# A change to a kernel

A Trainium2 kernel in Tile for eight cores. Each change is traced through the code before it is run; then its result is given, and at the end why.

## The inputs

From the reference program:

~~~python
kernel_name = 'mk_adaln_d1_jaxref_r8_4a8789'
_drawn_inputs = setup_float32
def setup_float32(seed: int=0):
    np.random.seed(seed)
    _w = jnp.asarray
    def _L0_attn_setup():
        import jax, jax.numpy as jnp
        import numpy as np
        N_HEAD = 16
        key = jax.random.key(0)
        k1, k2, k3 = jax.random.split(key, 3)
        B, T, C = (4, 256, 256)
        x = jax.random.normal(k1, (B, T, C), dtype=jnp.float32)
        w_attn = jax.random.normal(k2, (C, 3 * C), dtype=jnp.float32) * (1.0 / np.sqrt(C))
        b_attn = jnp.zeros((3 * C,), dtype=jnp.float32)
        w_proj = jax.random.normal(k3, (C, C), dtype=jnp.float32) * (1.0 / np.sqrt(C))
        b_proj = jnp.zeros((C,), dtype=jnp.float32)
        return {'x': x, 'w_attn': w_attn, 'b_attn': b_attn, 'w_proj': w_proj, 'b_proj': b_proj}
    _L0_attn_in = _L0_attn_setup()
    def _L0_ffn_setup():
        import jax, jax.numpy as jnp
        import numpy as np
        GROUP_SIZE = 64
        def ternary_quant(w_fp32, g=GROUP_SIZE):
            w = w_fp32.astype(jnp.bfloat16)
            w_g = w.reshape(-1, g)
            scale = jnp.clip(jnp.mean(jnp.abs(w_g), axis=-1, keepdims=True), 1e-08, None)
            q = jnp.clip(jnp.round(w_g / scale), -1, 1)
            w_hat = (q * scale).reshape(w.shape)
            return w + jax.lax.stop_gradient(w_hat - w)
        def rms_norm(x):
            eps = jnp.finfo(x.dtype).eps.astype(jnp.float32)
            xf = x.astype(jnp.float32)
            inv = jax.lax.rsqrt(jnp.mean(xf * xf, axis=-1, keepdims=True) + eps)
            return (xf * inv).astype(x.dtype)
        key = jax.random.key(0)
        k1, k2, k3 = jax.random.split(key, 3)
        B, S, D = (2, 256, 256)
        H = 4 * D
        x = jax.random.normal(k1, (B, S, D), dtype=jnp.float32).astype(jnp.bfloat16)
        w_gate_up = jax.random.normal(k2, (2 * H, D), dtype=jnp.float32) * 0.02
        w_proj = jax.random.normal(k3, (D, H), dtype=jnp.float32) * 0.02
        return {'x': x, 'w_gate_up': w_gate_up, 'w_proj': w_proj}
    _L0_ffn_in = _L0_ffn_setup()
    _L0_c = _w((lambda *s: np.random.randn(*s).astype(np.float32) * 0.05)(4, 256))
    _L0_wmod = _w((lambda *s: np.random.randn(*s).astype(np.float32) * 0.05)(256, 6 * 256) * 256 ** (-0.5))
    _d = {'L0_attn_x': _L0_attn_in['x'], 'L0_attn_w_attn': _L0_attn_in['w_attn'], 'L0_attn_b_attn': _L0_attn_in['b_attn'], 'L0_attn_w_proj': _L0_attn_in['w_proj'], 'L0_attn_b_proj': _L0_attn_in['b_proj'], 'L0_ffn_w_gate_up': _L0_ffn_in['w_gate_up'], 'L0_ffn_w_proj': _L0_ffn_in['w_proj'], 'L0_c': _L0_c, 'L0_wmod': _L0_wmod}
    _x0 = _d['L0_attn_x']
    _d['L0_attn_x'] = jax.random.normal(jax.random.fold_in(jax.random.key(0), 1), (4, 256, 256), dtype=_x0.dtype)
    del _x0
    return _d
def setup_float32(seed=0):
    import zlib
    import numpy as np
    out = dict(_drawn_inputs(seed))
    spreads = {'L0_attn_b_attn': (0.0, 0.293), 'L0_attn_b_proj': (0.0, 0.303)}
    factors = {}
    for name, (base, spread) in spreads.items():
        noise = np.random.default_rng([zlib.crc32(name.encode()), seed]).standard_normal(out[name].shape)
        drawn = base * np.exp(spread * noise) if base else spread * noise
        out[name] = jnp.asarray(drawn.astype(out[name].dtype))
    for name, factor in factors.items():
        out[name] = (out[name] * factor).astype(out[name].dtype)
    return out
def setup_inputs():
    return {k: jnp.asarray(v).astype(jnp.bfloat16) for k, v in setup_float32(0).items()}
~~~

## The kernel

This version passes the check below.

~~~python
import numpy as np
import concourse.bass as bass
from concourse import mybir
BF = mybir.dt.bfloat16
F32 = mybir.dt.float32
ACT = mybir.ActivationFunctionType
ALU = mybir.AluOpType
AX = mybir.AxisListType
ET = mybir.EngineType
NEG = -1.0e30
MAGIC = 12582912.0
def input_shard_spec():
    b = ("core_a", "core_b")
    r = ("core_a", "core_b", "hbm")
    return {
        "L0_attn_x": (b, None, None),
        "L0_c": (b, None),
        "L0_ffn_w_gate_up": (r, None),
        "L0_ffn_w_proj": (None, r),
    }
def _consts():
    import ml_dtypes
    c = np.zeros((2, 128, 640), np.float32)
    k = np.arange(128)
    for h in range(2):
        tok = 2 * np.arange(128) + h
        for t in range(2):
            c[h, :, t * 128:(t + 1) * 128] = (t * 128 + k)[:, None] == tok[None, :]
        lo = np.where(k[None, :] <= tok[:64, None], 0.0, NEG)
        hi = np.where(128 + k[None, :] <= tok[64:, None], 0.0, NEG)
        c[h, :, 256:384] = np.concatenate([lo, lo])
        c[h, :, 384:512] = np.concatenate([hi, hi])
        c[h, :, 512:576] = lo.T
        c[h, :, 576:640] = hi.T
    return c.astype(ml_dtypes.bfloat16)
def kernel(tc, ins, outs):
    nc = tc.nc
    V, S, G, T, SP = nc.vector, nc.scalar, nc.gpsimd, nc.tensor, nc.sync
    cdram = nc.inline_tensor(_consts(), name="kconst")
    groups = [list(range(8))]
    with (
        tc.sbuf_pool(name="sb", bufs=1) as sb,
        tc.psum_pool(name="ps", bufs=1) as ps,
        tc.manual_schedule(engines={ET.PE, ET.Activation, ET.DVE, ET.Pool, ET.SP}),
    ):
        def bank(name, tag, shape=(128, 512), dt=F32):
            return ps.tile(list(shape), dt, name=name, tag=tag, bufs={"s1": 4, "s2": 3, "y": 1}[tag])
        LNEXP = "natural_log_exp_and_others"
        S.preload_act_table_set(LNEXP)
        xt = sb.tile([128, 2, 256], BF, name="xt")
        SP.dma_start(out=xt[:], in_=ins["L0_attn_x"][0].rearrange("(t p) n -> p t n", p=128))
        ct = sb.tile([128, 2], BF, name="ct")
        S.dma_start(out=ct[:], in_=ins["L0_c"][0, :].rearrange("(p k) -> p k", k=2))
        wmod = sb.tile([128, 2, 1536], BF, name="wmod")
        wm = ins["L0_wmod"].rearrange("(p k) n -> p k n", k=2)
        S.dma_start(out=wmod[:, :, 0:512], in_=wm[:, :, 0:512])
        wa = sb.tile([128, 2, 768], BF, name="wa")
        pid = SP.partition_id()
        h = SP.snap(pid % 2)
        sel = sb.tile([128, 256], BF, name="sel")
        cd = cdram[bass.ds(h, 1), :, :].rearrange("a p f -> p (a f)")
        SP.dma_start(out=sel[:], in_=cd[:, 0:256])
        SP.dma_start(out=wa[:], in_=ins["L0_attn_w_attn"].rearrange("(k p) n -> p k n", p=128))
        bz = sb.tile([128, 128], BF, name="bz")
        V.memset(bz[:], 0.0)
        S.dma_start(out=bz[0:6, :], in_=ins["L0_attn_b_attn"].rearrange("(a n) -> a n", a=6))
        SP.dma_start(out=bz[6:8, :], in_=ins["L0_attn_b_proj"].rearrange("(a n) -> a n", a=2))
        wf = sb.tile([128, 768], BF, name="wf")
        SP.dma_start(
            out=wf[:, 0:512].rearrange("p (k n) -> p k n", k=2),
            in_=ins["L0_ffn_w_gate_up"].rearrange("(k p) n -> p k n", p=128),
        )
        SP.dma_start(
            out=wf[:, 512:768].rearrange("p (k n) -> p k n", k=2),
            in_=ins["L0_ffn_w_proj"].rearrange("(k p) n -> p k n", p=128),
        )
        km = sb.tile([128, 384], BF, name="km")
        SP.dma_start(out=km[:], in_=cd[:, 256:640])
        m1lo, m1hi = km[:, 0:128], km[:, 128:256]
        SP.dma_start(out=wmod[:, :, 512:1536], in_=wm[:, :, 512:1536])
        wp = sb.tile([128, 2, 256], BF, name="wp")
        SP.dma_start(out=wp[:], in_=ins["L0_attn_w_proj"].rearrange("(k p) n -> p k n", p=128))
        ones = sb.tile([128, 512], BF, name="ones")
        V.memset(ones[:], 1.0)
        vaug = sb.tile([128, 2, 16, 17], BF, name="vaug")
        V.memset(vaug[:], 1.0)
        eps1 = sb.tile([128, 1], F32, name="eps1")
        V.memset(eps1[:], 1e-5)
        eps2 = sb.tile([128, 1], F32, name="eps2")
        V.memset(eps2[:], float(np.finfo(np.float32).eps))
        ident = sb.tile([128, 128], BF, name="ident")
        G.memset(ident[:], 1.0)
        G.affine_select(out=ident[:], in_=ident[:], pattern=[[1, 128]], base=0, channel_multiplier=-1,
                        compare_op=ALU.is_equal, fill=0.0)
        hm = sb.tile([128, 8, 64], BF, name="hm")
        G.memset(hm[:], 1.0)
        G.affine_select(out=hm[:], in_=hm[:], pattern=[[-16, 8], [0, 64]], base=0, channel_multiplier=1,
                        compare_op=ALU.is_ge, fill=0.0)
        G.affine_select(out=hm[:], in_=hm[:], pattern=[[16, 8], [0, 64]], base=15, channel_multiplier=-1,
                        compare_op=ALU.is_ge, fill=0.0)
        pT = sb.tile([128, 4, 4, 2, 2, 64], BF, name="pT")
        G.memset(pT[:, :, :, 1, 0, :], 0.0)
        warm = bank("warm", "y")
        def fill(n, w=128, bk=None):
            for _ in range(n):
                T.matmul((bk or warm)[:, 0:w], lhsT=ones[:, 0:128], rhs=ones[:, 0:w], start=True, stop=True)
        fill(8, 512)
        w3 = wf[:].rearrange("p (g n) -> p g n", n=64)
        asum = sb.tile([128, 12], F32, name="asum")
        scl = sb.tile([128, 12], BF, name="scl")
        rcp = sb.tile([128, 12], F32, name="rcp")
        u_ = sb.tile([128, 12, 64], F32, name="u_")
        qt = sb.tile([128, 12, 64], BF, name="qt")
        wq = sb.tile([128, 768], BF, name="wq")
        def quant_a(g0_, g1_):
            V.tensor_reduce(out=asum[:, g0_:g1_], in_=w3[:, g0_:g1_], axis=AX.X, op=ALU.add, apply_absolute_value=True)
        def quant_s1():
            V.tensor_scalar(out=scl[:], in0=asum[:], scalar1=1.0 / 64, scalar2=1e-8, op0=ALU.mult, op1=ALU.max)
        def quant_s2():
            V.tensor_scalar(out=rcp[:], in0=scl[:], scalar1=257.0 / 256.0, scalar2=None, op0=ALU.mult)
        def quant_s3():
            V.reciprocal(out=rcp[:], in_=rcp[:])
            G.tensor_tensor(out=u_[:], in0=w3, in1=rcp[:].unsqueeze(2).to_broadcast([128, 12, 64]), op=ALU.mult)
        def quant_b():
            V.tensor_scalar(out=u_[:], in0=u_[:], scalar1=MAGIC, scalar2=-MAGIC, op0=ALU.add, op1=ALU.add)
            V.tensor_scalar(out=qt[:], in0=u_[:], scalar1=1.0, scalar2=-1.0, op0=ALU.min, op1=ALU.max)
            G.tensor_tensor(out=wq[:].rearrange("p (g n) -> p g n", n=64), in0=qt[:],
                            in1=scl[:].unsqueeze(2).to_broadcast([128, 12, 64]), op=ALU.mult)
        hn = sb.tile([128, 2, 256], BF, name="hn")
        st = sb.tile([128, 2, 6], F32, name="st")
        mv = sb.tile([128, 2, 2], F32, name="mv")
        lv = sb.tile([128, 2], F32, name="lv")
        rs = sb.tile([128, 2], F32, name="rs")
        cc_ = sb.tile([128, 2], F32, name="cc_")
        sg_ = sb.tile([128, 3, 2], F32, name="sg_")
        sc = sb.tile([128, 2], BF, name="sc")
        for t in range(2):
            V.bn_stats(out=st[:, t, :], in_=xt[:, t, :])
        for t in range(2):
            V.bn_aggr(out=mv[:, t, :], in_=st[:, t, :])
        V.tensor_scalar(out=cc_[:], in0=ct[:], scalar1=-80.0, scalar2=None, op0=ALU.max)
        S.activation(out=lv[:], in_=mv[:, :, 1], func=ACT.Ln, bias=eps1[:])
        S.activation(out=rs[:], in_=lv[:], func=ACT.Exp, scale=-0.5)
        S.activation(out=sg_[:, 0], in_=cc_[:], func=ACT.Exp, scale=-1.0)
        S.activation(out=sg_[:, 1], in_=sg_[:, 0], func=ACT.Ln, bias=1.0)
        S.activation(out=sg_[:, 2], in_=sg_[:, 1], func=ACT.Exp, scale=-1.0)
        for t in range(2):
            V.tensor_scalar(out=hn[:, t, :], in0=xt[:, t, :], scalar1=mv[:, t, 0:1], scalar2=rs[:, t:t + 1],
                            op0=ALU.subtract, op1=ALU.mult)
        V.tensor_tensor(out=sc[:], in0=sg_[:, 2], in1=ct[:], op=ALU.mult)
        def modcols(mps, which, col):
            for cb in range(2):
                for k in range(2):
                    o = which * 256 + cb * 128
                    T.matmul(mps[:, col + cb:col + cb + 1], lhsT=wmod[:, k, o:o + 128], rhs=sc[:, k:k + 1],
                             start=(k == 0), stop=(k == 1))
        mc = sb.tile([128, 12], F32, name="mc")
        mps = bank("mps", "s2", (128, 4))
        hT = sb.tile([128, 2, 384], BF, name="hT")
        tps = [bank("tp%d" % cb, "s2", (128, 384)) for cb in range(2)]
        for t in range(2):
            for cb in range(2):
                T.matmul(tps[cb][:, t * 128:(t + 1) * 128], lhsT=hn[:, t, cb * 128:(cb + 1) * 128], rhs=ident[:],
                         start=(t == 0), stop=False)
                T.matmul(tps[cb][:, 256:384], lhsT=hn[:, t, cb * 128:(cb + 1) * 128], rhs=sel[:, t * 128:(t + 1) * 128],
                         start=False, stop=(t == 1))
            if t == 0:
                modcols(mps, 0, 0)
                modcols(mps, 1, 2)
                V.tensor_copy(out=mc[:, 0:2], in_=mps[:, 0:2])
                V.tensor_scalar(out=mc[:, 2:4], in0=mps[:, 2:4], scalar1=1.0, scalar2=None, op0=ALU.add)
        V.tensor_scalar(out=hT[:, 0, :], in0=tps[0][:], scalar1=mc[:, 2:3], scalar2=mc[:, 0:1], op0=ALU.mult, op1=ALU.add)
        S.activation(out=hT[:, 1, :], in_=tps[1][:], func=ACT.Identity, scale=mc[:, 3:4], bias=mc[:, 1:2])
        bps = bank("bps", "s1", (128, 8))
        T.matmul(bps[:], lhsT=bz[:], rhs=ident[:, 0:8], start=True, stop=True)
        V.tensor_copy(out=mc[:, 4:12], in_=bps[:])
        bvc = sb.tile([128, 2], BF, name="bvc")
        S.copy(out=bvc[:], in_=bps[:, 4:6])
        qT = sb.tile([128, 2, 2, 64], BF, name="qT")
        kT = sb.tile([128, 2, 256], BF, name="kT")
        qe = sb.tile([128, 2, 2, 8, 64], BF, name="qe")
        def qmm(out, J):
            for cb in range(2):
                T.matmul(out, lhsT=wa[:, cb, J * 128:(J + 1) * 128], rhs=hT[:, cb, 256:384], start=(cb == 0), stop=(cb == 1))
        def kmm(out, J):
            for cb in range(2):
                T.matmul(out, lhsT=wa[:, cb, 256 + J * 128:256 + (J + 1) * 128], rhs=hT[:, cb, 0:256], start=(cb == 0), stop=(cb == 1))
        qp0 = bank("qp0", "s1", (128, 2, 64))
        kp0 = bank("kp0", "s1", (128, 256))
        qk1 = bank("qk1", "s1", (128, 384))
        qmm(qp0[:], 0)
        kmm(kp0[:], 0)
        qmm(qk1[:, 0:128], 1)
        kmm(qk1[:, 128:384], 1)
        quant_a(0, 12)
        S.activation(out=qT[:, 0], in_=qp0[:], func=ACT.Identity, bias=mc[:, 4:5])
        S.activation(out=kT[:, 0, :], in_=kp0[:], func=ACT.Identity, bias=mc[:, 6:7])
        S.activation(out=qT[:, 1], in_=qk1[:, 0:128].rearrange("p (c q) -> p c q", c=2), func=ACT.Identity, bias=mc[:, 5:6])
        S.activation(out=kT[:, 1, :], in_=qk1[:, 128:384], func=ACT.Identity, bias=mc[:, 7:8])
        def expand(J, c):
            V.tensor_tensor(out=qe[:, J, c], in0=qT[:, J, c].unsqueeze(1).to_broadcast([128, 8, 64]), in1=hm[:], op=ALU.mult)
        expand(0, 1)
        quant_s1()
        expand(0, 0)
        quant_s2()
        expand(1, 1)
        quant_s3()
        vp = bank("vp", "s2", (128, 2, 256))
        def vmm(t):
            for cb in range(2):
                T.matmul(vp[:, t, :], lhsT=hT[:, cb, t * 128:(t + 1) * 128], rhs=wa[:, cb, 512:768], start=(cb == 0), stop=False)
            for cb in range(2):
                T.matmul(vp[:, t, cb * 128:(cb + 1) * 128], lhsT=bvc[:, cb:cb + 1].to_broadcast([128, 128]), rhs=ident[:],
                         start=False, stop=(cb == 1))
        vmm(0)
        nm = sb.tile([128, 4, 2, 2], BF, name="nm")
        def pass1(u):
            J, i0 = u // 2, 4 * (u % 2)
            hi = bank("hi%d" % u, "s1", (128, 2, 256))
            for p in range(2):
                T.matmul(hi[:, p, :], lhsT=qe[:, J, 1, i0 + 2 * p:i0 + 2 * p + 2, :].rearrange("p a b -> p (a b)"),
                         rhs=kT[:, J, :], start=(p == 0), stop=False)
            T.matmul(hi[:, :, 128:256], lhsT=ident[:], rhs=m1hi.unsqueeze(1).to_broadcast([128, 2, 128]), start=False, stop=True)
            lo = bank("lo%d" % u, "s1", (128, 2, 128))
            for p in range(2):
                T.matmul(lo[:, p, :], lhsT=qe[:, J, 0, i0 + 2 * p:i0 + 2 * p + 2, :].rearrange("p a b -> p (a b)"),
                         rhs=kT[:, J, 0:128], start=(p == 0), stop=False)
            T.matmul(lo[:], lhsT=ident[:], rhs=m1lo.unsqueeze(1).to_broadcast([128, 2, 128]), start=False, stop=True)
            with nc.allow_low_precision(reason="row max rounded to bf16, used alike in numerator and denominator"):
                V.tensor_reduce(out=nm[:, u, 1, :], in_=hi[:], axis=AX.X, op=ALU.max, negate=True)
                V.tensor_reduce(out=nm[:, u, 0, :], in_=lo[:], axis=AX.X, op=ALU.max, negate=True)
        nmk = sb.tile([128, 4, 2, 2, 128], BF, name="nmk")
        def maxmask(u, c, e):
            e.tensor_tensor(out=nmk[:, u, c], in0=(m1hi if c else m1lo).unsqueeze(1).to_broadcast([128, 2, 128]),
                            in1=nm[:, u, c, :].unsqueeze(2).to_broadcast([128, 2, 128]), op=ALU.add)
        def pass2(u):
            J, i0 = u // 2, 4 * (u % 2)
            b1 = bank("b1%d" % u, "s2", (128, 4, 64))
            T.matmul(b1[:], lhsT=kT[:, J, 128:256], rhs=qe[:, J, 1, i0:i0 + 4, :], start=True, stop=False)
            b0 = bank("b0%d" % u, "s2", (128, 2, 4, 64))
            T.matmul(b0[:], lhsT=kT[:, J, 0:128], rhs=qe[:, J, :, i0:i0 + 4, :], start=True, stop=False)
            for p in range(2):
                T.matmul(b1[:, 2 * p:2 * p + 2, :], lhsT=nmk[:, u, 1, p, :], rhs=ident[:], start=False, stop=(p == 1))
            S.activation(out=pT[:, u, :, 1, 1, :], in_=b1[:], func=ACT.Exp, scale=0.25)
            for p in range(2):
                T.matmul(b0[:, 1, 2 * p:2 * p + 2, :], lhsT=nm[:, u, 1, p:p + 1].to_broadcast([128, 128]), rhs=ident[:],
                         start=False, stop=False)
            for p in range(2):
                T.matmul(b0[:, 0, 2 * p:2 * p + 2, :], lhsT=nmk[:, u, 0, p, :], rhs=ident[:], start=False, stop=(p == 1))
            S.activation(out=pT[:, u, :, 0].rearrange("k i c q -> k c i q"), in_=b0[:], func=ACT.Exp, scale=0.25)
        def pv(u, yp):
            for i in range(4):
                hd = 4 * u + i
                for t in range(2):
                    T.matmul(yp[:, hd % 8, :], lhsT=pT[:, u, i, t].rearrange("k c q -> k (c q)"), rhs=vaug[:, t, hd, :],
                             start=(t == 0), stop=(t == 1))
        wmine = sb.tile([128, 768], BF, name="wmine")
        wall = sb.tile([128, 8, 512], BF, name="wall")
        wlp = sb.tile([128, 8, 256], BF, name="wlp")
        def quant_t():
            wtp = bank("wtp", "s1", (128, 2, 256), BF)
            for rb in range(2):
                for db in range(2):
                    T.transpose(wtp[:, db, rb * 128:(rb + 1) * 128], wq[:, rb * 256 + db * 128:rb * 256 + (db + 1) * 128], ident[:])
            wtq = bank("wtq", "s1", (128, 256), BF)
            for cb in range(2):
                T.transpose(wtq[:, cb * 128:(cb + 1) * 128], wq[:, 512 + cb * 128:512 + (cb + 1) * 128], ident[:])
            V.tensor_copy(out=wmine[:, 0:512], in_=wtp[:].rearrange("p a b -> p (a b)"))
            S.copy(out=wmine[:, 512:768], in_=wtq[:])
        def gather_w():
            with tc.collective(replica_groups=groups, shared_outs=[wall[:], wlp[:]], sems=2) as cc:
                incs = [cc.remote_dma_broadcast_einops(dst[:], src, remote_sem=sem, repeat="R p f -> S p R f")
                        for dst, src, sem in ((wall, wmine[:, 0:512], cc.sems[0]), (wlp, wmine[:, 512:768], cc.sems[1]))]
                for dst, sem, inc in zip((wall, wlp), cc.sems, incs):
                    cc.wait_inc(sem, inc, acquire=[dst[:]])
        mc2 = sb.tile([128, 4], F32, name="mc2")
        g0 = sb.tile([128, 4], F32, name="g0")
        gm = sb.tile([128, 4], F32, name="gm")
        gs = sb.tile([128, 4], F32, name="gs")
        gc = sb.tile([128, 4], BF, name="gc")
        bpg = sb.tile([128, 2], BF, name="bpg")
        grow = sb.tile([128, 512], BF, name="grow")
        wpg = sb.tile([128, 2, 256], BF, name="wpg")
        state = {}
        def gates_a():
            mps2 = bank("mps2", "s2", (128, 8))
            modcols(mps2, 3, 0)
            modcols(mps2, 4, 2)
            modcols(mps2, 2, 4)
            modcols(mps2, 5, 6)
            state["mps2"] = mps2
        def gates_b():
            mps2 = state["mps2"]
            S.copy(out=mc2[:, 0:2], in_=mps2[:, 0:2])
            S.activation(out=mc2[:, 2:4], in_=mps2[:, 2:4], func=ACT.Identity, bias=1.0)
            S.copy(out=g0[:], in_=mps2[:, 4:8])
            G.tensor_scalar(out=gs[:], in0=g0[:], scalar1=0.0, scalar2=0.5, op0=ALU.is_ge, op1=ALU.subtract)
            G.tensor_tensor(out=gm[:], in0=gs[:], in1=g0[:], op=ALU.mult)
            G.tensor_scalar(out=gm[:], in0=gm[:], scalar1=4.0, scalar2=0.5, op0=ALU.mult, op1=ALU.max)
            G.tensor_tensor(out=gc[:], in0=gm[:], in1=gs[:], op=ALU.mult)
            G.tensor_tensor(out=bpg[:], in0=mc[:, 10:12], in1=gc[:, 0:2], op=ALU.mult)
        def gates_c():
            gps = bank("gps", "s2")
            for i in range(4):
                T.matmul(gps[:, i * 128:(i + 1) * 128], lhsT=gc[:, i:i + 1].to_broadcast([128, 128]), rhs=ident[:],
                         start=True, stop=True)
            S.copy(out=grow[:], in_=gps[:])
        def gates_d():
            V.tensor_tensor(out=wpg[:], in0=wp[:], in1=grow[:, 0:256].unsqueeze(1).to_broadcast([128, 2, 256]), op=ALU.mult)
        pass1(0)
        vmm(1)
        S.copy(out=vaug[:, :, :, 0:16], in_=vp[:].rearrange("p t (h d) -> p t h d", d=16))
        maxmask(0, 1, V)
        maxmask(0, 0, V)
        expand(1, 0)
        pass1(1)
        maxmask(1, 1, V)
        gates_a()
        ypa = bank("ypa", "y", (128, 8, 17))
        pass2(0)
        maxmask(1, 0, G)
        gates_b()
        pass1(2)
        maxmask(2, 1, V)
        pass2(1)
        maxmask(2, 0, G)
        pv(0, ypa)
        quant_b()
        pass1(3)
        maxmask(3, 1, V)
        maxmask(3, 0, V)
        gates_c()
        pass2(2)
        gates_d()
        pv(1, ypa)
        yn = sb.tile([128, 256], BF, name="yn")
        yT = sb.tile([128, 2, 128], BF, name="yT")
        rc = sb.tile([128, 2, 8], F32, name="rc")
        def norm(half, yp):
            V.reciprocal(out=rc[:, half, :], in_=yp[:, :, 16])
            V.tensor_tensor(out=yn[:, half * 128:(half + 1) * 128].rearrange("p (h d) -> p h d", d=16), in0=yp[:, :, 0:16],
                            in1=rc[:, half, :].unsqueeze(2).to_broadcast([128, 8, 16]), op=ALU.mult)
        def ytrans(half):
            ytp = bank("ytp%d" % half, "s2", (128, 128), BF)
            T.transpose(ytp[:], yn[:, half * 128:(half + 1) * 128], ident[:])
            V.tensor_copy(out=yT[:, half], in_=ytp[:])
        wpb = sb.tile([128, 8, 256], BF, name="wpb")
        norm(0, ypa)
        ypb = bank("ypb", "s1", (128, 8, 17))
        pass2(3)
        quant_t()
        gather_w()
        for j in range(4):
            G.tensor_tensor(out=wpb[:, j, :], in0=wlp[:, j, :], in1=grow[:, 256:512], op=ALU.mult)
        pv(2, ypb)
        zp = bank("zp", "s1", (128, 256))
        for t in range(2):
            T.matmul(zp[:], lhsT=sel[:, t * 128:(t + 1) * 128], rhs=xt[:, t, :], start=(t == 0), stop=False)
        for cb in range(2):
            T.matmul(zp[:, cb * 128:(cb + 1) * 128], lhsT=bpg[:, cb:cb + 1].to_broadcast([128, 128]), rhs=ident[:], start=False, stop=False)
        ytrans(0)
        pv(3, ypb)
        T.matmul(zp[:], lhsT=yT[:, 0, :], rhs=wpg[:, 0, :], start=False, stop=False)
        norm(1, ypb)
        junk = bank("junk", "y")
        fill(3, bk=junk)
        ytrans(1)
        fill(3, bk=junk)
        T.matmul(zp[:], lhsT=yT[:, 1, :], rhs=wpg[:, 1, :], start=False, stop=True)
        x1 = zp
        st2 = sb.tile([128, 6], F32, name="st2")
        mv2 = sb.tile([128, 2], F32, name="mv2")
        lv2 = sb.tile([128, 1], F32, name="lv2")
        rs2 = sb.tile([128, 1], F32, name="rs2")
        V.bn_stats(out=st2[:], in_=x1[:])
        V.bn_aggr(out=mv2[:], in_=st2[:])
        S.activation(out=lv2[:], in_=mv2[:, 1:2], func=ACT.Ln, bias=eps1[:])
        S.activation(out=rs2[:], in_=lv2[:], func=ACT.Exp, scale=-0.5)
        S.preload_act_table(ACT.Silu)
        x1s = sb.tile([128, 256], F32, name="x1s")
        h2 = sb.tile([128, 256], BF, name="h2")
        h2T = sb.tile([128, 2, 128], BF, name="h2T")
        fill(18, bk=junk)
        for cb in range(2):
            V.tensor_scalar(out=h2[:, cb * 128:(cb + 1) * 128], in0=x1[:, cb * 128:(cb + 1) * 128], scalar1=mv2[:, 0:1],
                            scalar2=rs2[:], op0=ALU.subtract, op1=ALU.mult)
        for cb in range(2):
            tp2 = bank("tp2%d" % cb, "s2", (128, 128), BF)
            T.transpose(tp2[:], h2[:, cb * 128:(cb + 1) * 128], ident[:])
            V.tensor_scalar(out=h2T[:, cb, :], in0=tp2[:], scalar1=mc2[:, 2 + cb:3 + cb], scalar2=mc2[:, cb:cb + 1],
                            op0=ALU.mult, op1=ALU.add)
        fill(6, bk=junk)
        wg = wall[:]
        def wcol(db, hid):
            r, o = hid // 256, hid % 256
            return wg[:, r, db * 256 + o:db * 256 + o + 128]
        fT = sb.tile([128, 8, 128], BF, name="fT")
        sg = sb.tile([128, 8, 128], BF, name="sg")
        chunks = [(0, 2), (2, 2), (4, 2), (6, 2)]
        V.tensor_tensor(out=wpb[:, 4:8, :], in0=wlp[:, 4:8, :],
                        in1=grow[:, 256:512].unsqueeze(1).to_broadcast([128, 4, 256]), op=ALU.mult)
        gps_ = [bank("gp%d" % i, "s2", (128, 2, 128)) for i in range(3)]
        gps_.append(None)
        ups_ = [None] * 4
        def gmm(ci, ten, base):
            for db in range(2):
                for j in range(2):
                    T.matmul(ten[:, j, :], lhsT=wcol(db, base + (2 * ci + j) * 128), rhs=h2T[:, db, :],
                             start=(db == 0 and j == 0), stop=(db == 1 and j == 1))
        def gate(ci):
            if gps_[ci] is None:
                gps_[ci] = bank("gp%d" % ci, "s2", (128, 2, 128))
            gmm(ci, gps_[ci], 0)
            S.activation(out=sg[:, 2 * ci:2 * ci + 2, :], in_=gps_[ci][:], func=ACT.Silu)
        def upp(ci):
            ups_[ci] = bank("up%d" % ci, "s1", (128, 2, 128))
            gmm(ci, ups_[ci], 1024)
            V.tensor_tensor(out=fT[:, 2 * ci:2 * ci + 2, :], in0=ups_[ci][:], in1=sg[:, 2 * ci:2 * ci + 2, :], op=ALU.mult)
        gate(0)
        upp(0)
        S.copy(out=x1s[:], in_=x1[:])
        gate(1)
        upp(1)
        gate(2)
        gate(3)
        S.preload_act_table_set(LNEXP)
        upp(2)
        upp(3)
        gram = bank("gram", "s2", (128, 128))
        fp = bank("fp", "s1", (128, 256))
        def gramm(js):
            for j in js:
                T.matmul(gram[:], lhsT=fT[:, j, :], rhs=fT[:, j, :], start=(j == 0), stop=(j == 7))
        def fpm(js):
            for j in js:
                T.matmul(fp[:], lhsT=fT[:, j, :], rhs=wpb[:, j, :], start=(j == 0), stop=(j == 7))
        gramm(range(0, 4))
        fpm(range(0, 2))
        gramm(range(4, 8))
        fpm(range(2, 8))
        gj = sb.tile([128, 128], F32, name="gj")
        ss = sb.tile([128, 1], F32, name="ss")
        V.scalar_tensor_tensor(out=gj[:], in0=gram[:], scalar=1.0 / 1024, in1=ident[:], op0=ALU.mult, op1=ALU.mult, accum_out=ss[:])
        li = sb.tile([128, 1], F32, name="li")
        ri = sb.tile([128, 1], F32, name="ri")
        S.activation(out=li[:], in_=ss[:], func=ACT.Ln, bias=eps2[:])
        S.activation(out=ri[:], in_=li[:], func=ACT.Exp, scale=-0.5)
        ot = sb.tile([128, 256], BF, name="ot")
        V.scalar_tensor_tensor(out=ot[:], in0=fp[:], scalar=ri[:], in1=x1s[:], op0=ALU.mult, op1=ALU.add)
        oall = sb.tile([128, 8, 256], BF, name="oall")
        ov = outs[0].rearrange("b (p h) c -> p b (h c)", h=2)
        with tc.collective(replica_groups=groups, shared_outs=[oall[:]], sems=2) as cc:
            for i, sem in enumerate(cc.sems):
                inc = cc.remote_dma_broadcast_einops(oall[64 * i:64 * i + 64], ot[64 * i:64 * i + 64], remote_sem=sem,
                                                     repeat="R p f -> S p R f")
                cc.wait_inc(sem, inc, acquire=[oall[64 * i:64 * i + 64]])
        for i, e in enumerate((SP, S)):
            e.dma_start(out=ov[64 * i:64 * i + 64], in_=oall[64 * i:64 * i + 64].rearrange("p (b h) c -> p b (h c)", h=2))
~~~

## The check

Each version is built for the chip and then run in the instruction-level simulator with its race detector on. The run must end, and the outputs must be finite and agree with the reference within bounds. A version can fail by a data race, a semaphore race, a deadlock, NaN or inf, wrong values, a read of memory that it has not written, or a refusal by the build. The simulator fills memory that was never written with NaN and refuses most reads of bytes that still belong to an earlier tile. Tile gives a tile its slot at its first write; tiles of one tag take their slots in the order in which the code first writes them, while other ready work may be reordered; a deadlock over slots is found when the kernel is built. The race detector takes semaphore waits and drains, with what follows from them, as order. Queue order serves between TensorE's matmuls and transposes, except in the row-tile case below; on another engine it does not order a compute instruction's write after an earlier compute instruction's read, whatever the distance. It also counts as data races, when nothing orders them, two engines on one PSUM bank and 32-partition quadrant, reads included; two matmuls from different row tiles of one tiling mode into one bank and quadrant; and two Pool instructions in which different Q7 cores both read or both write the same 16 partitions, the cores being counted from each operand's start partition. A wait on an engine's compute instruction covers its earlier compute instructions. Most reads of SBUF or PSUM bytes last written under another tensor's name are refused, padding included.

## Change 1, to the kernel above

~~~diff
--- before.py
+++ after.py
@@ -1,3 +1,4 @@
+from contextlib import ExitStack
 import numpy as np
 import concourse.bass as bass
 from concourse import mybir
@@ -26,12 +27,10 @@
         tok = 2 * np.arange(128) + h
         for t in range(2):
             c[h, :, t * 128:(t + 1) * 128] = (t * 128 + k)[:, None] == tok[None, :]
+        hi = np.where(128 + k[None, :] <= tok[64:, None], 0.0, NEG)
         lo = np.where(k[None, :] <= tok[:64, None], 0.0, NEG)
-        hi = np.where(128 + k[None, :] <= tok[64:, None], 0.0, NEG)
-        c[h, :, 256:384] = np.concatenate([lo, lo])
         c[h, :, 384:512] = np.concatenate([hi, hi])
-        c[h, :, 512:576] = lo.T
-        c[h, :, 576:640] = hi.T
+        c[h, :, 512:640] = np.concatenate([lo, lo])
     return c.astype(ml_dtypes.bfloat16)
 def kernel(tc, ins, outs):
     nc = tc.nc
@@ -41,6 +40,7 @@
     with (
         tc.sbuf_pool(name="sb", bufs=1) as sb,
         tc.psum_pool(name="ps", bufs=1) as ps,
+        ExitStack() as stack,
         tc.manual_schedule(engines={ET.PE, ET.Activation, ET.DVE, ET.Pool, ET.SP}),
     ):
         def bank(name, tag, shape=(128, 512), dt=F32):
@@ -74,9 +74,11 @@
             out=wf[:, 512:768].rearrange("p (k n) -> p k n", k=2),
             in_=ins["L0_ffn_w_proj"].rearrange("(k p) n -> p k n", p=128),
         )
-        km = sb.tile([128, 384], BF, name="km")
-        SP.dma_start(out=km[:], in_=cd[:, 256:640])
-        m1lo, m1hi = km[:, 0:128], km[:, 128:256]
+        kTx = [sb.tile([128, 2, 3, 128], BF, name="kTx%d" % p) for p in range(2)]
+        for p in range(2):
+            o = slice(64 - 64 * p, 128 - 64 * p)
+            SP.dma_start(out=kTx[p][o].rearrange("p j t k -> p j (t k)"),
+                         in_=cd[o, 256:640].unsqueeze(1).to_broadcast([64, 2, 384]))
         SP.dma_start(out=wmod[:, :, 512:1536], in_=wm[:, :, 512:1536])
         wp = sb.tile([128, 2, 256], BF, name="wp")
         SP.dma_start(out=wp[:], in_=ins["L0_attn_w_proj"].rearrange("(k p) n -> p k n", p=128))
@@ -92,14 +94,25 @@
         G.memset(ident[:], 1.0)
         G.affine_select(out=ident[:], in_=ident[:], pattern=[[1, 128]], base=0, channel_multiplier=-1,
                         compare_op=ALU.is_equal, fill=0.0)
-        hm = sb.tile([128, 8, 64], BF, name="hm")
-        G.memset(hm[:], 1.0)
-        G.affine_select(out=hm[:], in_=hm[:], pattern=[[-16, 8], [0, 64]], base=0, channel_multiplier=1,
-                        compare_op=ALU.is_ge, fill=0.0)
-        G.affine_select(out=hm[:], in_=hm[:], pattern=[[16, 8], [0, 64]], base=15, channel_multiplier=-1,
-                        compare_op=ALU.is_ge, fill=0.0)
+        hmx = [sb.tile([128, 4, 64], BF, name="hmx%d" % p) for p in range(2)]
+        for p in range(2):
+            a, o = slice(64 * p, 64 * p + 64), slice(64 - 64 * p, 128 - 64 * p)
+            G.memset(hmx[p][:], 1.0)
+            G.affine_select(out=hmx[p][a], in_=hmx[p][a], pattern=[[-16, 4], [0, 64]], base=0, channel_multiplier=1,
+                            compare_op=ALU.is_ge, fill=0.0)
+            G.affine_select(out=hmx[p][a], in_=hmx[p][a], pattern=[[16, 4], [0, 64]], base=15, channel_multiplier=-1,
+                            compare_op=ALU.is_ge, fill=0.0)
+            G.affine_select(out=hmx[p][o], in_=hmx[p][o], pattern=[[0, 4], [1, 64]], base=0, channel_multiplier=-1,
+                            compare_op=ALU.is_equal, fill=0.0)
+        qTx = [sb.tile([128, 2, 2, 64], BF, name="qTx%d" % p) for p in range(2)]
+        for p in range(2):
+            V.memset(qTx[p][:], 1.0)
         pT = sb.tile([128, 4, 4, 2, 2, 64], BF, name="pT")
         G.memset(pT[:, :, :, 1, 0, :], 0.0)
+        wmine = sb.tile([128, 768], BF, name="wmine")
+        wall = sb.tile([128, 8, 512], BF, name="wall")
+        wlp = sb.tile([128, 8, 256], BF, name="wlp")
+        cc = stack.enter_context(tc.collective(replica_groups=groups, shared_outs=[wall[:], wlp[:]], sems=2))
         warm = bank("warm", "y")
         def fill(n, w=128, bk=None):
             for _ in range(n):
@@ -114,16 +127,14 @@
         wq = sb.tile([128, 768], BF, name="wq")
         def quant_a(g0_, g1_):
             V.tensor_reduce(out=asum[:, g0_:g1_], in_=w3[:, g0_:g1_], axis=AX.X, op=ALU.add, apply_absolute_value=True)
-        def quant_s1():
-            V.tensor_scalar(out=scl[:], in0=asum[:], scalar1=1.0 / 64, scalar2=1e-8, op0=ALU.mult, op1=ALU.max)
-        def quant_s2():
-            V.tensor_scalar(out=rcp[:], in0=scl[:], scalar1=257.0 / 256.0, scalar2=None, op0=ALU.mult)
-        def quant_s3():
-            V.reciprocal(out=rcp[:], in_=rcp[:])
-            G.tensor_tensor(out=u_[:], in0=w3, in1=rcp[:].unsqueeze(2).to_broadcast([128, 12, 64]), op=ALU.mult)
+        def quant_s():
+            G.tensor_scalar(out=scl[:], in0=asum[:], scalar1=1.0 / 64, scalar2=1e-8, op0=ALU.mult, op1=ALU.max)
+            G.tensor_scalar(out=rcp[:], in0=scl[:], scalar1=257.0 / 256.0, scalar2=None, op0=ALU.mult)
+            G.tensor_tensor(out=u_[:], in0=w3, in1=rcp[:].unsqueeze(2).to_broadcast([128, 12, 64]), op=ALU.divide)
         def quant_b():
             V.tensor_scalar(out=u_[:], in0=u_[:], scalar1=MAGIC, scalar2=-MAGIC, op0=ALU.add, op1=ALU.add)
             V.tensor_scalar(out=qt[:], in0=u_[:], scalar1=1.0, scalar2=-1.0, op0=ALU.min, op1=ALU.max)
+        def quant_c():
             G.tensor_tensor(out=wq[:].rearrange("p (g n) -> p g n", n=64), in0=qt[:],
                             in1=scl[:].unsqueeze(2).to_broadcast([128, 12, 64]), op=ALU.mult)
         hn = sb.tile([128, 2, 256], BF, name="hn")
@@ -176,35 +187,50 @@
         V.tensor_copy(out=mc[:, 4:12], in_=bps[:])
         bvc = sb.tile([128, 2], BF, name="bvc")
         S.copy(out=bvc[:], in_=bps[:, 4:6])
-        qT = sb.tile([128, 2, 2, 64], BF, name="qT")
-        kT = sb.tile([128, 2, 256], BF, name="kT")
-        qe = sb.tile([128, 2, 2, 8, 64], BF, name="qe")
+        qe = [sb.tile([128, 2, 2, 4, 64], BF, name="qe%d" % p) for p in range(2)]
         def qmm(out, J):
             for cb in range(2):
                 T.matmul(out, lhsT=wa[:, cb, J * 128:(J + 1) * 128], rhs=hT[:, cb, 256:384], start=(cb == 0), stop=(cb == 1))
         def kmm(out, J):
             for cb in range(2):
-                T.matmul(out, lhsT=wa[:, cb, 256 + J * 128:256 + (J + 1) * 128], rhs=hT[:, cb, 0:256], start=(cb == 0), stop=(cb == 1))
-        qp0 = bank("qp0", "s1", (128, 2, 64))
-        kp0 = bank("kp0", "s1", (128, 256))
-        qk1 = bank("qk1", "s1", (128, 384))
+                for lo, n in ((0, 256), (256, 128)):
+                    T.matmul(out[:, lo:lo + n], lhsT=wa[:, cb, 256 + J * 128:256 + (J + 1) * 128], rhs=hT[:, cb, 0:n],
+                             start=(cb == 0 and lo == 0), stop=(cb == 1))
+        def evac_q(u, src, e):
+            J, p = u // 2, u % 2
+            r = slice(64 * p, 64 * p + 64)
+            out, in_, b = qTx[p][r, J].rearrange("p c q -> p (c q)"), src[r], mc[r, 4 + J:5 + J]
+            if e is S:
+                S.activation(out=out, in_=in_, func=ACT.Identity, bias=b)
+            else:
+                e.tensor_scalar(out=out, in0=in_, scalar1=b, scalar2=None, op0=ALU.add)
+        def evac_k(u, src, t0, t1, e):
+            J, p = u // 2, u % 2
+            r = slice(64 * p, 64 * p + 64)
+            out, in_, b = kTx[p][r, J, t0:t1].rearrange("p t k -> p (t k)"), src[r], mc[r, 6 + J:7 + J]
+            if e is S:
+                S.activation(out=out, in_=in_, func=ACT.Identity, bias=b)
+            else:
+                e.tensor_scalar(out=out, in0=in_, scalar1=b, scalar2=None, op0=ALU.add)
+        def expand(u, c0, c1, e):
+            J, p, n = u // 2, u % 2, c1 - c0
+            e.tensor_tensor(out=qe[p][:, J, c0:c1], in0=qTx[p][:, J, c0:c1].unsqueeze(2).to_broadcast([128, n, 4, 64]),
+                            in1=hmx[p][:].unsqueeze(1).to_broadcast([128, n, 4, 64]), op=ALU.mult)
+        qp0 = bank("qp0", "s1", (128, 128))
+        kp0 = bank("kp0", "s1", (128, 384))
         qmm(qp0[:], 0)
-        kmm(kp0[:], 0)
+        kmm(kp0, 0)
+        qk1 = bank("qk1", "s2", (128, 512))
         qmm(qk1[:, 0:128], 1)
-        kmm(qk1[:, 128:384], 1)
+        kmm(qk1[:, 128:512], 1)
         quant_a(0, 12)
-        S.activation(out=qT[:, 0], in_=qp0[:], func=ACT.Identity, bias=mc[:, 4:5])
-        S.activation(out=kT[:, 0, :], in_=kp0[:], func=ACT.Identity, bias=mc[:, 6:7])
-        S.activation(out=qT[:, 1], in_=qk1[:, 0:128].rearrange("p (c q) -> p c q", c=2), func=ACT.Identity, bias=mc[:, 5:6])
-        S.activation(out=kT[:, 1, :], in_=qk1[:, 128:384], func=ACT.Identity, bias=mc[:, 7:8])
-        def expand(J, c):
-            V.tensor_tensor(out=qe[:, J, c], in0=qT[:, J, c].unsqueeze(1).to_broadcast([128, 8, 64]), in1=hm[:], op=ALU.mult)
-        expand(0, 1)
-        quant_s1()
-        expand(0, 0)
-        quant_s2()
-        expand(1, 1)
-        quant_s3()
+        evac_q(0, qp0[:], S)
+        evac_k(0, kp0[:], 0, 3, S)
+        expand(0, 1, 2, V)
+        quant_s()
+        expand(0, 0, 1, V)
+        evac_q(1, qp0[:], S)
+        evac_k(1, kp0[:], 0, 3, S)
         vp = bank("vp", "s2", (128, 2, 256))
         def vmm(t):
             for cb in range(2):
@@ -215,38 +241,35 @@
         vmm(0)
         nm = sb.tile([128, 4, 2, 2], BF, name="nm")
         def pass1(u):
-            J, i0 = u // 2, 4 * (u % 2)
+            J, par = u // 2, u % 2
             hi = bank("hi%d" % u, "s1", (128, 2, 256))
             for p in range(2):
-                T.matmul(hi[:, p, :], lhsT=qe[:, J, 1, i0 + 2 * p:i0 + 2 * p + 2, :].rearrange("p a b -> p (a b)"),
-                         rhs=kT[:, J, :], start=(p == 0), stop=False)
-            T.matmul(hi[:, :, 128:256], lhsT=ident[:], rhs=m1hi.unsqueeze(1).to_broadcast([128, 2, 128]), start=False, stop=True)
+                T.matmul(hi[:, p, :], lhsT=qe[par][:, J, 1, 2 * p:2 * p + 2, :].rearrange("p a b -> p (a b)"),
+                         rhs=kTx[par][:, J, 0:2, :].rearrange("p t k -> p (t k)"), start=(p == 0), stop=(p == 1))
             lo = bank("lo%d" % u, "s1", (128, 2, 128))
             for p in range(2):
-                T.matmul(lo[:, p, :], lhsT=qe[:, J, 0, i0 + 2 * p:i0 + 2 * p + 2, :].rearrange("p a b -> p (a b)"),
-                         rhs=kT[:, J, 0:128], start=(p == 0), stop=False)
-            T.matmul(lo[:], lhsT=ident[:], rhs=m1lo.unsqueeze(1).to_broadcast([128, 2, 128]), start=False, stop=True)
+                T.matmul(lo[:, p, :], lhsT=qe[par][:, J, 0, 2 * p:2 * p + 2, :].rearrange("p a b -> p (a b)"),
+                         rhs=kTx[par][:, J, 2, :], start=(p == 0), stop=(p == 1))
             with nc.allow_low_precision(reason="row max rounded to bf16, used alike in numerator and denominator"):
                 V.tensor_reduce(out=nm[:, u, 1, :], in_=hi[:], axis=AX.X, op=ALU.max, negate=True)
                 V.tensor_reduce(out=nm[:, u, 0, :], in_=lo[:], axis=AX.X, op=ALU.max, negate=True)
-        nmk = sb.tile([128, 4, 2, 2, 128], BF, name="nmk")
-        def maxmask(u, c, e):
-            e.tensor_tensor(out=nmk[:, u, c], in0=(m1hi if c else m1lo).unsqueeze(1).to_broadcast([128, 2, 128]),
-                            in1=nm[:, u, c, :].unsqueeze(2).to_broadcast([128, 2, 128]), op=ALU.add)
         def pass2(u):
-            J, i0 = u // 2, 4 * (u % 2)
+            J, par = u // 2, u % 2
             b1 = bank("b1%d" % u, "s2", (128, 4, 64))
-            T.matmul(b1[:], lhsT=kT[:, J, 128:256], rhs=qe[:, J, 1, i0:i0 + 4, :], start=True, stop=False)
+            T.matmul(b1[:], lhsT=kTx[par][:, J, 1, :], rhs=qe[par][:, J, 1], start=True, stop=False)
             b0 = bank("b0%d" % u, "s2", (128, 2, 4, 64))
-            T.matmul(b0[:], lhsT=kT[:, J, 0:128], rhs=qe[:, J, :, i0:i0 + 4, :], start=True, stop=False)
+            T.matmul(b0[:, 1], lhsT=kTx[par][:, J, 0, :], rhs=qe[par][:, J, 1], start=True, stop=False)
+            T.matmul(b0[:, 0], lhsT=kTx[par][:, J, 2, :], rhs=qe[par][:, J, 0], start=False, stop=False)
+            def shift(out, c, p, stop):
+                T.matmul(out[:, 2 * p:2 * p + 2, :], lhsT=nm[:, u, c, p:p + 1].to_broadcast([128, 128]), rhs=ident[:],
+                         start=False, stop=stop)
             for p in range(2):
-                T.matmul(b1[:, 2 * p:2 * p + 2, :], lhsT=nmk[:, u, 1, p, :], rhs=ident[:], start=False, stop=(p == 1))
+                shift(b1, 1, p, p == 1)
             S.activation(out=pT[:, u, :, 1, 1, :], in_=b1[:], func=ACT.Exp, scale=0.25)
             for p in range(2):
-                T.matmul(b0[:, 1, 2 * p:2 * p + 2, :], lhsT=nm[:, u, 1, p:p + 1].to_broadcast([128, 128]), rhs=ident[:],
-                         start=False, stop=False)
+                shift(b0[:, 1], 1, p, False)
             for p in range(2):
-                T.matmul(b0[:, 0, 2 * p:2 * p + 2, :], lhsT=nmk[:, u, 0, p, :], rhs=ident[:], start=False, stop=(p == 1))
+                shift(b0[:, 0], 0, p, p == 1)
             S.activation(out=pT[:, u, :, 0].rearrange("k i c q -> k c i q"), in_=b0[:], func=ACT.Exp, scale=0.25)
         def pv(u, yp):
             for i in range(4):
@@ -254,9 +277,6 @@
                 for t in range(2):
                     T.matmul(yp[:, hd % 8, :], lhsT=pT[:, u, i, t].rearrange("k c q -> k (c q)"), rhs=vaug[:, t, hd, :],
                              start=(t == 0), stop=(t == 1))
-        wmine = sb.tile([128, 768], BF, name="wmine")
-        wall = sb.tile([128, 8, 512], BF, name="wall")
-        wlp = sb.tile([128, 8, 256], BF, name="wlp")
         def quant_t():
             wtp = bank("wtp", "s1", (128, 2, 256), BF)
             for rb in range(2):
@@ -268,11 +288,10 @@
             V.tensor_copy(out=wmine[:, 0:512], in_=wtp[:].rearrange("p a b -> p (a b)"))
             S.copy(out=wmine[:, 512:768], in_=wtq[:])
         def gather_w():
-            with tc.collective(replica_groups=groups, shared_outs=[wall[:], wlp[:]], sems=2) as cc:
-                incs = [cc.remote_dma_broadcast_einops(dst[:], src, remote_sem=sem, repeat="R p f -> S p R f")
-                        for dst, src, sem in ((wall, wmine[:, 0:512], cc.sems[0]), (wlp, wmine[:, 512:768], cc.sems[1]))]
-                for dst, sem, inc in zip((wall, wlp), cc.sems, incs):
-                    cc.wait_inc(sem, inc, acquire=[dst[:]])
+            for dst, src, sem in ((wall, wmine[:, 0:512], cc.sems[0]), (wlp, wmine[:, 512:768], cc.sems[1])):
+                inc = cc.remote_dma_broadcast_einops(dst[:], src, remote_sem=sem, repeat="R p f -> S p R f")
+                cc.wait_inc(sem, inc, acquire=[dst[:]])
+            stack.close()
         mc2 = sb.tile([128, 4], F32, name="mc2")
         g0 = sb.tile([128, 4], F32, name="g0")
         gm = sb.tile([128, 4], F32, name="gm")
@@ -308,29 +327,30 @@
         def gates_d():
             V.tensor_tensor(out=wpg[:], in0=wp[:], in1=grow[:, 0:256].unsqueeze(1).to_broadcast([128, 2, 256]), op=ALU.mult)
         pass1(0)
+        expand(1, 0, 2, V)
         vmm(1)
+        pass1(1)
         S.copy(out=vaug[:, :, :, 0:16], in_=vp[:].rearrange("p t (h d) -> p t h d", d=16))
-        maxmask(0, 1, V)
-        maxmask(0, 0, V)
-        expand(1, 0)
-        pass1(1)
-        maxmask(1, 1, V)
-        gates_a()
+        evac_q(2, qk1[:, 0:128], S)
+        evac_k(2, qk1[:, 128:512], 0, 3, S)
         ypa = bank("ypa", "y", (128, 8, 17))
         pass2(0)
-        maxmask(1, 0, G)
+        evac_q(3, qk1[:, 0:128], V)
+        evac_k(3, qk1[:, 128:512], 0, 3, V)
+        quant_b()
+        expand(2, 0, 2, V)
+        expand(3, 0, 2, G)
+        quant_c()
+        gates_a()
+        pass1(2)
         gates_b()
-        pass1(2)
-        maxmask(2, 1, V)
         pass2(1)
-        maxmask(2, 0, G)
         pv(0, ypa)
-        quant_b()
         pass1(3)
-        maxmask(3, 1, V)
-        maxmask(3, 0, V)
+        quant_t()
+        pass2(2)
+        gather_w()
         gates_c()
-        pass2(2)
         gates_d()
         pv(1, ypa)
         yn = sb.tile([128, 256], BF, name="yn")
@@ -348,8 +368,6 @@
         norm(0, ypa)
         ypb = bank("ypb", "s1", (128, 8, 17))
         pass2(3)
-        quant_t()
-        gather_w()
         for j in range(4):
             G.tensor_tensor(out=wpb[:, j, :], in0=wlp[:, j, :], in1=grow[:, 256:512], op=ALU.mult)
         pv(2, ypb)
~~~

### Trace

1. The hunks in order:
 - `_consts`: columns 256:384 become zero, 384:512 hold `hi` twice, 512:640 hold `lo` twice.
 - An `ExitStack` is added.
 - `km` goes. `kTx[p]` [128,2,3,128] gets a DMA into its "other" 64 partitions.
 - `hm` goes. `hmx[p]` is built on Pool with half-partition `affine_select`s. `qTx[p]` is set to 1.0. The weight collective opens early.
 - Quant scales move to Pool, with `ALU.divide`. `quant_c` is split off.
 - Q and K evacuations become per unit. `kmm` writes 384 columns. `qk1` moves from tag `s1` to `s2`.
 - `pass1`/`pass2` drop the mask matmuls. `nmk`/`maxmask` go.
 - `gather_w` broadcasts and waits one tensor at a time, then calls `stack.close()`.
 - The main sequence is reordered.

2. Does the folded mask give the same scores? For p=0, rows 0:64 of `qe` are q times the head mask. Rows 64:128 are 1.0 times `hmx`, kept where `q - ch == 0`. `kTx` row 64+q holds [0, hi[q], lo[q]]. The product at (q,k) is q·k plus `hi[q,k]` for t=1, plus `lo[q,k]` for t=2, and plus 0 for t=0. For p=1 the halves swap. Unit u=3 has J=1, p=1: `r`=64:128 and heads 12..15, which `pv` reads as `hd = 4*u+i`. The arithmetic matches the old mask, given that `affine_select` counts channels from the slice start. The Trainium skill does not state that count, so this stays a small residue.

3. Are all bytes written first? `kTx[p][o]` is filled for both j and all three t from `to_broadcast([64, 2, 384])`. `kTx[p][r, J, 0:3]` comes from `evac_k`. `qTx` is memset whole, then its `r` half is overwritten. `hmx` is memset whole. Removed names (`km`, `hm`, `qT`, `kT`, `nmk`, `quant_s1`) have no printed reader left. Nothing is unwritten.

4. Do the PSUM flags hold in `kmm`? The first matmul (cb=0, lo=0) starts and clears the bank's bits. The second (cb=0, lo=256) does not start, finds clear bits and overwrites. By the bits, both cb=1 matmuls add. In `qk1`, `qmm` has finished before `kmm`'s start clears bits but not data, as the Trainium skill's PSUM page says. 128+384 = 512 fp32, one bank exactly. In `pass2`, `b0[:, 1]` starts, `b0[:, 0]` overwrites on clear bits, and the four `shift` matmuls add. In `pass1` the p=1 half does not start and lands on clear bits. By the bits, these close.

5. Can the slots deadlock? `s2` (3 slots) is first written in the order tp0, tp1, mps, qk1, vp, b10, b00. When b00 is first written, vp has been released by the `vaug` copy, while qk1 still awaits `evac_k(3,…, V)`. Even if b00 took qk1's slot, V reaches that evacuation after the reductions of `pass1(1)`, none of which needs b00. mps2, b11 and b01 then follow slots freed by S exponentials and V evacuations. `s1` (4 slots): bps, qp0, kp0, hi0, lo0, hi1, lo1. lo0 takes bps's slot; hi1 and lo1 need `evac_q(1)` and `evac_k(1)`, both ahead of them. wtp and wtq follow reductions. No cycle appears.

6. Does the Pool order block anything? The queue runs `quant_s`, `expand(3)`, `quant_c`, `gates_b`, the broadcasts with their waits, then `wpb`. `quant_c` needs `qt` from `quant_b` on V, which needs `u_` from `quant_s`. `quant_t` then follows on PE, and `gather_w` after it. Every core sends `wall` before waiting for it and `wlp` before waiting for that, on separate semaphores. The early opening changes only when readiness is signalled. What `tc.collective` emits on entry is left out.

7. Are the new operands legal? Pool touches only SBUF, among it `asum`, `scl`, `rcp`, `w3`, `qTx[1]`, `hmx[1]`. V's `evac_q`/`evac_k` has one PSUM tensor input and a pointer scalar. S reads rows 0:64 and V rows 64:128 of `qk1`, which are different quadrants. `expand` has both inputs starting at partition 0, so no mixed quadrants. The Trainium skill does not say whether Pool takes `ALU.divide` in this form; no fault is drawn from that.

8. Which Q7 cores do the half-partition `affine_select`s use? The check counts cores from each operand's start partition. A full-tile `G.memset(hmx[p][:])` works partitions 64..127 with cores 4..7. A call on `[64:128]` works the same partitions with cores 0..3. The passing code's Pool compute calls all ran over full 128-partition tiles, so this mixture is new.

9. The Pool calls, traced:
 - memset hmx0, cores 0..7.
 - two selects on hmx0[0:64], cores 0..3.
 - select on hmx0[64:128], cores 0..3 on partitions 64..127. It depends on the hmx0 memset, and a wait on that also covers the earlier `ident` select.
 - memset hmx1, cores 4..7 write partitions 64..127.

 Question: what orders the last memset after the hmx0[64:128] select? It writes another tile and reads nothing, so no RAW, WAR or WAW edge joins them. The Trainium skill's GPSIMD page says consecutive Pool instructions are no barrier between the cores: core 4 can begin the hmx1 memset at partitions 64..79 while core 0 is still writing those partitions for hmx0. That is two Pool instructions in which different cores write the same 16 partitions, and no printed line supplies a wait.

10. Does it recur? For p=1 both `hmx[1][64:128]` selects run on cores 0..3 over 64..127. The next, on `hmx[1][0:64]`, depends only on the hmx1 memset. Then `G.memset(pT[:, :, :, 1, 0, :], 0.0)` writes 64..127 with cores 4..7, on a different tile with no dependency on the selects. This is a second such pair. The memset/select pairs inside one tile are joined by a true dependency, for which Tile emits the semaphore, so those close.

11. Could something else order the first pair? A wait on the hmx1 memset would have to name a later Pool tick, and that memset uses a fresh `bufs=1` slot with its own tag. Its slot gives it no earlier owner to wait for. Only an unstated rule in Tile for Pool cores would add one.

12. Weighing: masks, the PSUM bits, slots and the gather hold by steps 2 to 6. The Pool core overlap of steps 9 and 10 sits at the kernel's start, follows code order under the manual schedule, and is met before anything else. The forecast is a data race between `affine_select` on `hmx[0][64:128]` and the memset of `hmx[1]`. Doubt remains only over whether Tile itself orders such Pool pairs.

Verdict before the run: it fails with a data race (chance of passing: 38 in 100).

### Result

The version was refused by the build.

~~~text
AssertionError: tensor_tensor on nc.gpsimd: divide with in0 dt.bfloat16, in1 dt.float32 and out dt.float32 has no Pool-engine datapath: with a floating-point out the Pool engine runs only pow, or add, subtract and mult on floating-point inputs (neuron-cc: NCC_IBIR766 "the Pool engine only supports pow/add/subtract/mult for float TensorTensor", or NCC_IXCG966 / NCC_IXCG083 when in0 is a 32- or 64-bit integer); use nc.vector.tensor_tensor
~~~

## Why change 1 failed

Another version passed the same check. Against the failing version:

~~~diff
--- before.py
+++ after.py
@@ -130,7 +130,9 @@
         def quant_s():
             G.tensor_scalar(out=scl[:], in0=asum[:], scalar1=1.0 / 64, scalar2=1e-8, op0=ALU.mult, op1=ALU.max)
             G.tensor_scalar(out=rcp[:], in0=scl[:], scalar1=257.0 / 256.0, scalar2=None, op0=ALU.mult)
-            G.tensor_tensor(out=u_[:], in0=w3, in1=rcp[:].unsqueeze(2).to_broadcast([128, 12, 64]), op=ALU.divide)
+        def quant_u():
+            V.reciprocal(out=rcp[:], in_=rcp[:])
+            G.tensor_tensor(out=u_[:], in0=w3, in1=rcp[:].unsqueeze(2).to_broadcast([128, 12, 64]), op=ALU.mult)
         def quant_b():
             V.tensor_scalar(out=u_[:], in0=u_[:], scalar1=MAGIC, scalar2=-MAGIC, op0=ALU.add, op1=ALU.add)
             V.tensor_scalar(out=qt[:], in0=u_[:], scalar1=1.0, scalar2=-1.0, op0=ALU.min, op1=ALU.max)
@@ -195,7 +197,7 @@
             for cb in range(2):
                 for lo, n in ((0, 256), (256, 128)):
                     T.matmul(out[:, lo:lo + n], lhsT=wa[:, cb, 256 + J * 128:256 + (J + 1) * 128], rhs=hT[:, cb, 0:n],
-                             start=(cb == 0 and lo == 0), stop=(cb == 1))
+                             start=(cb == 0 and lo == 0), stop=(cb == 1 and lo == 256))
         def evac_q(u, src, e):
             J, p = u // 2, u % 2
             r = slice(64 * p, 64 * p + 64)
@@ -229,6 +231,7 @@
         expand(0, 1, 2, V)
         quant_s()
         expand(0, 0, 1, V)
+        quant_u()
         evac_q(1, qp0[:], S)
         evac_k(1, kp0[:], 0, 3, S)
         vp = bank("vp", "s2", (128, 2, 256))
~~~

The rule comes from the message: with a floating-point out, the Pool engine runs `tensor_tensor` only for pow, or for add, subtract and mult on floating-point inputs.

The change rewrote the quantiser's scaling in `quant_s` as `G.tensor_tensor(out=u_[:], in0=w3, in1=rcp[:].unsqueeze(2).to_broadcast([128, 12, 64]), op=ALU.divide)`. Here `w3` is a view of `wf`, which is BF; `rcp` and `u_` are F32. These are exactly the types the message names: bfloat16, float32, float32 out. The builder asserts on that call, so no program exists.

In the passing kernel, `quant_s3` took the reciprocal on V and multiplied on G. A multiply on floating-point inputs is on the permitted list, and that protected the same operands.

The repair restores this split. `quant_u` runs `V.reciprocal(out=rcp[:], in_=rcp[:])` and then the G call with `op=ALU.mult`, and a call `quant_u()` is added after `expand(0, 0, 1, V)`. This removes the unsupported operation rather than silencing the check. The other edit, `stop=(cb == 1 and lo == 256)`, does not bear on the refusal.

The trace in hindsight. Step 7 went wrong. It reached the deciding operand and dismissed it: "The Trainium skill does not say whether Pool takes `ALU.divide` in this form; no fault is drawn from that." A rule not found was taken as leave. The diff removed a working V reciprocal plus G mult for one G divide, and nothing else in the passing kernel has Pool divide, so legality was an open question that deserved weight.

Steps 8 to 12 forecast a race between the select on `hmx[0][64:128]` and the memset of `hmx[1]`. The two calls write different tiles, but the check's Pool rule does not ask for shared bytes: it counts different cores writing the same 16 partitions. Those lines remain in the version that passed, so the check reported no such race there and the forecast was wrong about the check. Nothing printed shows what, if anything, orders the pair, so the pass alone does not settle the chip. Step 12 also expected the race to be met before anything else, but a refusal by the build comes before any run.

Step 5 gave lo0 bps's slot. With bps, qp0 and kp0 on `s1`, hi0 takes the fourth of 4, so lo0 does need a freed slot, and bps is free once V and S have read it.

Step 6 put the gather's waits in the Pool queue. By default `cc.wait_inc` executes nothing and holds no engine: it declares the count, and this core's later accesses to the buffers in `acquire=` wait for it. Its finding that the gather does not block is unaffected.

To carry over. When a change moves an arithmetic step to Pool or gives Pool a new ALU operation, check that operation against what Pool supports for those dtypes; a floating-point `tensor_tensor` divide there is refused by the build.
